# A change to a kernel

A Trainium2 kernel in raw Bass for eight cores. Each change is traced through the code before it is run; then its result is given, and at the end why.

## The inputs

From the reference program:

~~~python
kernel_name = 'mk_adj_resnorm_d1_adj_r2_9a4e15'
_drawn_inputs = setup_inputs
def setup_inputs(seed: int=0):
    np.random.seed(seed)
    _w = jnp.asarray
    def _rec_inputs():
        import jax
        import jax.numpy as jnp
        _gk = jax.random.key(seed)
        x = 7.22e-05 + 1 * jax.random.normal(jax.random.fold_in(_gk, 1), (128, 128, 512), jnp.float32)
        _a = jax.random.bernoulli(jax.random.fold_in(_gk, 2), 0.03125, (128, 128, 128))
        _a = jnp.logical_or(_a, jnp.eye(128, dtype=bool))
        adj = _a.astype(jnp.int32)
        return (x, adj)
    x, adj = _rec_inputs()
    def _L0_gnn_setup():
        import jax, jax.numpy as jnp
        import numpy as np
        import math
        D_MODEL = 512
        N_HEADS = 16
        D_HEAD = D_MODEL // N_HEADS
        B, S = (4, 1024)
        key = jax.random.key(seed)
        ks = jax.random.split(key, 10)
        x = jax.random.normal(ks[0], (B, S, D_MODEL), dtype=jnp.float32)
        mask = jax.random.randint(ks[1], (B, S, S), 0, 2, dtype=jnp.int32)
        eye = jnp.eye(S, dtype=jnp.int32)[None]
        mask = jnp.maximum(mask, eye)
        std = 1.0 / math.sqrt(D_MODEL)
        Wq = jax.random.normal(ks[2], (D_MODEL, D_MODEL), dtype=jnp.float32) * std
        Wk = jax.random.normal(ks[3], (D_MODEL, D_MODEL), dtype=jnp.float32) * std
        Wv = jax.random.normal(ks[4], (D_MODEL, D_MODEL), dtype=jnp.float32) * std
        Wo = jax.random.normal(ks[5], (D_MODEL, D_MODEL), dtype=jnp.float32) * std
        bq = jnp.zeros((D_MODEL,), dtype=jnp.float32)
        bk = jnp.zeros((D_MODEL,), dtype=jnp.float32)
        bv = jnp.zeros((D_MODEL,), dtype=jnp.float32)
        bo = jnp.zeros((D_MODEL,), dtype=jnp.float32)
        return {'x': x, 'mask': mask, 'Wq': Wq, 'bq': bq, 'Wk': Wk, 'bk': bk, 'Wv': Wv, 'bv': bv, 'Wo': Wo, 'bo': bo}
    _L0_gnn_all = _L0_gnn_setup()
    _L0_gnn_in = {k: v for k, v in _L0_gnn_all.items() if k in ('Wq', 'bq', 'Wk', 'bk', 'Wv', 'bv', 'Wo', 'bo')}
    del _L0_gnn_all
    return {'x': x, 'adj': adj, 'L0_gnn_Wq': _L0_gnn_in['Wq'], 'L0_gnn_bq': _L0_gnn_in['bq'], 'L0_gnn_Wk': _L0_gnn_in['Wk'], 'L0_gnn_bk': _L0_gnn_in['bk'], 'L0_gnn_Wv': _L0_gnn_in['Wv'], 'L0_gnn_bv': _L0_gnn_in['bv'], 'L0_gnn_Wo': _L0_gnn_in['Wo'], 'L0_gnn_bo': _L0_gnn_in['bo']}
def setup_inputs(seed=0):
    import zlib
    import numpy as np
    out = dict(_drawn_inputs(seed))
    spreads = {'L0_gnn_bq': (0.0, 0.1),
     'L0_gnn_bk': (0.0, 0.1),
     'L0_gnn_bv': (0.0, 0.1),
     'L0_gnn_bo': (0.0, 0.1)}
    factors = {}
    for name, (base, spread) in spreads.items():
        noise = np.random.default_rng([zlib.crc32(name.encode()), seed]).standard_normal(out[name].shape)
        drawn = base * np.exp(spread * noise) if base else spread * noise
        out[name] = jnp.asarray(drawn.astype(out[name].dtype))
    for name, factor in factors.items():
        out[name] = (out[name] * factor).astype(out[name].dtype)
    return out
~~~

## The kernel

This version passes the check below.

~~~python
from contextlib import ExitStack
import concourse.bass as bass
import numpy as np
from concourse import mybir
ALU = mybir.AluOpType
ACT = mybir.ActivationFunctionType
F32 = mybir.dt.float32
F32R = mybir.dt.float32r
I32 = mybir.dt.int32
AX_X = mybir.AxisListType.X
NCORES = 8
P = 128
GB = 4
DH = 32
MASKED = -3.0e38
EPS = 1e-5
def gnn_attention(nc, xT, x, adj, Wk, Wq, Wv, Wo, bkqv, bo, out):
    NB, S, D = x.shape
    KC = D // P
    H = D // DH
    HC = H // KC
    TOK = GB * S
    NG = NB // GB
    SCALE = float(DH) ** -0.5
    assert S == P and KC == GB == HC == 4 and NB % GB == 0 and NG >= 2 and NG % 2 == 0
    NU = NG * KC
    K, Q, V, O = range(4)
    A, B = range(2)
    ROW_SLOTS = 8
    V_SLOTS = 7
    OT_SLOTS = 6
    LAST = NU - 1
    FINAL = NB - GB
    WARM_UP = 10
    with ExitStack() as ctx:
        def sb(name, shape, dt=F32):
            return ctx.enter_context(nc.sbuf_tensor(name, shape, dt))
        def bank(name, shape):
            return ctx.enter_context(nc.psum_tensor(name, shape, F32))
        def sem(name):
            return ctx.enter_context(nc.semaphore(name))
        w_hi = [sb(f"w{w}_hi", [P, KC, D], F32R) for w in "kqvo"]
        w_lo = [sb(f"w{w}_lo", [P, KC, D], F32R) for w in "kqvo"]
        x_raw = sb("x_raw", [P, 2, TOK])
        w_raw = sb("w_raw", [P, D])
        xT_hi = [sb(f"xT_hi{i}", [P, KC, TOK], F32R) for i in range(2)]
        xT_lo = [sb(f"xT_lo{i}", [P, KC, TOK], F32R) for i in range(2)]
        k_all = sb("k_all", [P, 2, TOK])
        q_all = sb("q_all", [P, 2, TOK])
        v = sb("v", [P, V_SLOTS, D])
        probs = [sb(f"probs{i}", [P, H, S]) for i in range(2)]
        probsT = sb("probsT", [P, H, S])
        oT_hi = sb("oT_hi", [P, OT_SLOTS, TOK], F32R)
        oT_lo = sb("oT_lo", [P, OT_SLOTS, TOK], F32R)
        rows = sb("rows", [P, ROW_SLOTS, D])
        adj_in = sb("adj_in", [P, GB, S], I32)
        mask_add = sb("mask_add", [P, 2, GB, S])
        ident = sb("ident", [P, P])
        ident_r = sb("ident_r", [P, P], F32R)
        bias_cols = sb("bias_cols", [P, 3 * KC])
        bo_all = sb("bo_all", [P, D])
        neg_max = sb("neg_max", [P, 2, H])
        exp_sum = sb("exp_sum", [P, 2, H])
        inv_sum = sb("inv_sum", [P, 2, H])
        moments = sb("moments", [P, GB, 6])
        mean_var = sb("mean_var", [P, GB, 2])
        var_eps = sb("var_eps", [P, GB])
        rstd = sb("rstd", [P, GB])
        shift = sb("shift", [P, GB])
        minus_mean = sb("minus_mean", [P, GB])
        minus_half = sb("minus_half", [P, 2])
        eps = sb("eps", [P, 2])
        scores = bank("scores", [P, HC, GB * S])
        pT_bank = [bank(f"pT_bank{i}", [P, HC * S]) for i in range(2)]
        kq_bank = bank("kq_bank", [P, TOK])
        oy_bank = bank("oy_bank", [P, TOK])
        x_loaded = [[sem(f"x{i}_loaded{c}") for c in range(KC)] for i in range(2)]
        w_loaded = [[sem(f"w{w}_loaded{i}") for i in range(KC)] for w in "kqvo"]
        biases_loaded, bo_loaded = sem("biases_loaded"), sem("bo_loaded")
        adj_loaded = [sem(f"adj_loaded{i}") for i in range(GB)]
        rows_loaded = [sem(f"rows_loaded{i}") for i in range(ROW_SLOTS)]
        rows_stored = [sem(f"rows_stored{i}") for i in range(ROW_SLOTS)]
        cleared, ident_ready = sem("cleared"), sem("ident_ready")
        w_hi_ready = [sem(f"w{w}_hi_ready") for w in "kqvo"]
        w_lo_ready = [sem(f"w{w}_lo_ready") for w in "kqvo"]
        xT_hi_ready = sem("xT_hi_ready")
        xT_lo_first, xT_lo_ready = sem("xT_lo_first"), sem("xT_lo_ready")
        k_done, k_ready = sem("k_done"), sem("k_ready")
        q_done, q_ready = sem("q_done"), sem("q_ready")
        scores_done, masked, max_ready = sem("scores_done"), sem("masked"), sem("max_ready")
        exp_ready, inv_ready, probs_ready = sem("exp_ready"), sem("inv_ready"), sem("probs_ready")
        pT_done, pT_ready = sem("pT_done"), sem("pT_ready")
        mask_ready, v_done, v_ready = sem("mask_ready"), sem("v_done"), sem("v_ready")
        o_done, o_hi_ready, o_lo_ready = sem("o_done"), sem("o_hi_ready"), sem("o_lo_ready")
        y_done, bo_added, y_added = sem("y_done"), sem("bo_added"), sem("y_added")
        moments_ready, mean_ready = sem("moments_ready"), sem("mean_ready")
        var_ready, rstd_ready, normed = sem("var_ready"), sem("rstd_ready"), sem("normed")
        rows_hi_ready, rows_lo_ready = sem("rows_hi_ready"), sem("rows_lo_ready")
        minus_ready, shift_ready, final_normed = sem("minus_ready"), sem("shift_ready"), sem("final_normed")
        def w_staged(w, i):
            if w == V:
                return probs[1][:, HC * i:HC * (i + 1), :].rearrange("p h k -> p (h k)")
            if w < V and i < 2:
                return probs[0][:, HC * (2 * i + w):HC * (2 * i + w + 1), :].rearrange("p h k -> p (h k)")
            if w < V:
                return rows[:, GB, :] if (w, i) == (Q, 3) else v[:, GB + 2 * (i - 2) + w, :]
            return (rows[:, GB + 1, :], x_raw[:, 0, :], x_raw[:, 1, :], w_raw[:])[i]
        def bias(w, c):
            return bias_cols[:, KC * w + c:KC * w + c + 1]
        def x_staged(g, c):
            if g == 0:
                return probsT[:, HC * c:HC * (c + 1), :].rearrange("p h q -> p (h q)")
            return rows[:, c, :] if g == 1 else x_raw[:, c % 2, :]
        def v_batch(u, slot):
            r = u % KC
            if u < 2:
                b = 2 * u + slot
            elif r == 3:
                b = u + 2 + slot
            elif (r, slot) in ((0, A), (2, B)):
                b = u + 3 - r // 2
            else:
                return None
            return b if b < NB else None
        def o_batch(u, slot):
            r = u % KC
            if u >= KC and (r == 1 or (r, slot) in ((0, B), (2, A))):
                return u - 4 + (r == 2 or (r, slot) == (1, B))
            return None
        def o_batches(u):
            return [o_batch(u, slot) for slot in (A, B) if o_batch(u, slot) is not None]
        def o_bank(b, slot=None):
            if b < FINAL - 1:
                return pT_bank[slot][:]
            return (oy_bank[:], kq_bank[:])[b - FINAL + 1] if b <= FINAL else scores[:, b - FINAL - 1, :]
        def oT_cells(u):
            return oT_hi[:, u % OT_SLOTS, :], oT_lo[:, u % OT_SLOTS, :]
        def row_parts(b):
            return xT_hi[NG % 2][:, b - FINAL, :], xT_lo[NG % 2][:, b - FINAL, :]
        def ot_bank(u, half=None):
            if half == 1:
                return scores[:, HC - 1, :]
            return kq_bank[:] if 0 < u < LAST - 1 else oy_bank[:]
        def ot_cols(half):
            return slice(0, TOK) if half is None else slice(half * TOK // 2, (half + 1) * TOK // 2)
        def qk_bank(u, which):
            return oy_bank if which == Q else kq_bank
        def row_slot(b):
            return b % ROW_SLOTS
        def row_uses(b):
            return b // ROW_SLOTS + 1
        def row_cells(b):
            return rows[:, row_slot(b), :]
        def heads(i):
            return slice(HC * i, HC * (i + 1))
        def upto(eng, semaphore, count):
            if count > 0:
                eng.wait_ge(semaphore, count)
        def splits_x(u):
            g, r = u // KC + 1, u % KC
            if not 2 <= g < NG or r > 1:
                return []
            return [(g, 2 * r), (g, 2 * r + 1)]
        block = ctx.enter_context(nc.Block())
        @block.sync
        def _(sp):
            def load_x(g, c):
                if g == 2 and c < 2:
                    sp.wait_ge(w_lo_ready[O], c + 2)
                elif g >= 2:
                    sp.wait_ge(xT_lo_ready, KC * (g - 2) + c - 1)
                sp.dma_start(x_staged(g, c), xT[g, c]).then_inc(x_loaded[g % 2][c], 16)
            def load_weight(w, dram, i):
                sp.dma_start(w_staged(w, i), dram[i]).then_inc(w_loaded[w][i], 16)
            def load_adj(b):
                upto(sp, mask_ready, b - GB + 1)
                sp.dma_start(adj_in[:, b % GB, :], adj[b]).then_inc(adj_loaded[b % GB], 16)
            def load_rows(b):
                if b < GB:
                    sp.wait_ge(xT_lo_first, KC + b + 1)
                elif b < GB + 2:
                    sp.wait_ge(*((w_lo_ready[Q], KC) if b == GB else (w_lo_ready[O], 1)))
                upto(sp, rows_stored[row_slot(b)], 16 * (row_uses(b) - 1))
                sp.dma_start(row_cells(b), x[b]).then_inc(rows_loaded[row_slot(b)], 16)
            def store(b):
                if FINAL <= b < NB - 1:
                    sp.wait_ge(final_normed, b - FINAL + 1)
                else:
                    sp.wait_ge(normed, min(b, FINAL) + 1)
                sp.dma_start(out[b], row_cells(b)).then_inc(rows_stored[row_slot(b)], 16)
            load_weight(K, Wk, 0)
            for c in range(KC):
                load_x(0, c)
            load_weight(Q, Wq, 0)
            load_weight(K, Wk, 1)
            load_weight(Q, Wq, 1)
            sp.dma_start(bias_cols[:], bkqv).then_inc(biases_loaded, 16)
            for b in range(GB):
                load_adj(b)
            for i in range(KC):
                load_weight(V, Wv, i)
            load_weight(K, Wk, 2)
            load_weight(Q, Wq, 2)
            load_weight(K, Wk, 3)
            load_weight(Q, Wq, 3)
            for c in range(KC):
                load_x(1, c)
            for i in range(KC):
                load_weight(O, Wo, i)
            for b in range(GB, 2 * GB):
                load_adj(b)
            sp.dma_start(bo_all[:], bo.partition_broadcast(P)).then_inc(bo_loaded, 16)
            for b in range(GB):
                load_rows(b)
            load_x(2, 0)
            load_x(2, 1)
            for u in range(3, NU):
                if u >= KC and u + 4 < NB:
                    load_adj(u + 4)
                for b in o_batches(u - 1):
                    store(b)
                for g, c in splits_x(u):
                    if c < 2:
                        load_x(g, c + 2)
                    elif g + 1 < NG:
                        load_x(g + 1, c - 2)
                if u + 1 < FINAL:
                    load_rows(u + 1)
                elif u + 1 == FINAL:
                    for b in range(FINAL, NB):
                        load_rows(b)
            for b in range(FINAL, NB):
                store(b)
            for slot in range(ROW_SLOTS):
                sp.wait_ge(rows_stored[slot], 16 * len(range(slot, NB, ROW_SLOTS)))
        @block.gpsimd
        def _(pool):
            def w_low(w, i):
                pool.wait_ge(w_hi_ready[w], i + 1)
                nc.gpsimd.tensor_tensor(w_lo[w][:, i, :], w_staged(w, i), w_hi[w][:, i, :].bitcast(F32),
                                        ALU.subtract).then_inc(w_lo_ready[w], 1)
            def xT_low(g, c):
                pool.wait_ge(xT_hi_ready, KC * g + c + 1)
                nc.gpsimd.tensor_tensor(xT_lo[g % 2][:, c, :], x_staged(g, c),
                                        xT_hi[g % 2][:, c, :].bitcast(F32),
                                        ALU.subtract).then_inc(xT_lo_ready, 1)
            def mask(b):
                g, i = divmod(b, GB)
                pool.wait_ge(adj_loaded[i], 16 * (g + 1))
                upto(pool, masked, KC * KC * (g - 1))
                nc.gpsimd.tensor_scalar(mask_add[:, g % 2, i, :], adj_in[:, i, :], 0.0, MASKED,
                                        ALU.is_equal, ALU.mult).then_inc(mask_ready, 1)
            def add_bo(b):
                if b == 0:
                    pool.wait_ge(bo_loaded, 16)
                pool.wait_ge(rows_loaded[row_slot(b)], 16 * row_uses(b))
                nc.gpsimd.tensor_tensor(row_cells(b), row_cells(b), bo_all[:],
                                        ALU.add).then_inc(bo_added, 1)
            def inverse_deviation(b):
                cell = slice(b % GB, b % GB + 1)
                pool.wait_ge(mean_ready, b + 1)
                nc.gpsimd.tensor_tensor(var_eps[:, cell], mean_var[:, b % GB, 1:2], eps[:, :1],
                                        ALU.add).then_inc(var_ready, 1)
                pool.wait_ge(var_ready, b + 1)
                nc.gpsimd.tensor_tensor(rstd[:, cell], var_eps[:, cell], minus_half[:, :1],
                                        ALU.pow).then_inc(rstd_ready, 1)
            def final_scales(b):
                two = slice(b % GB, b % GB + 2)
                pool.wait_ge(mean_ready, b + 2)
                nc.gpsimd.tensor_tensor(var_eps[:, two], mean_var[:, two, 1], eps[:],
                                        ALU.add).then_inc(var_ready, 2)
                nc.gpsimd.tensor_scalar(minus_mean[:, two], mean_var[:, two, 0], -1.0, None,
                                        ALU.mult).then_inc(minus_ready, 1)
                pool.wait_ge(var_ready, b + 2)
                nc.gpsimd.tensor_tensor(rstd[:, two], var_eps[:, two], minus_half[:],
                                        ALU.pow).then_inc(rstd_ready, 2)
                pool.wait_ge(minus_ready, (b - FINAL) // 2 + 1)
                pool.wait_ge(rstd_ready, b + 2)
                nc.gpsimd.tensor_tensor(shift[:, two], minus_mean[:, two], rstd[:, two],
                                        ALU.mult).then_inc(shift_ready, 2)
            nc.gpsimd.memset(ident[:], 0.0).then_inc(cleared, 1)
            pool.wait_ge(cleared, 1)
            nc.gpsimd.affine_select(out=ident[:], in_=ident[:], compare_op=ALU.not_equal, fill=1.0, base=0,
                                    pattern=[[-1, P]], channel_multiplier=1).then_inc(ident_ready, 1)
            pool.wait_ge(ident_ready, 1)
            nc.gpsimd.tensor_copy(ident_r[:], ident[:]).then_inc(ident_ready, 1)
            nc.gpsimd.memset(minus_half[:], -0.5).then_inc(cleared, 1)
            nc.gpsimd.memset(eps[:], EPS).then_inc(cleared, 1)
            for b in range(GB):
                mask(b)
            pool.wait_ge(cleared, 3)
            for u in range(1, NU):
                for b in o_batches(u - 1):
                    inverse_deviation(b)
                if u == 2:
                    for i in range(KC):
                        w_low(O, i)
                if u < KC:
                    mask(u + GB - 1)
                if u == KC - 1:
                    mask(u + GB)
                if u >= KC and u + 4 < NB:
                    mask(u + 4)
                for g, c in splits_x(u):
                    xT_low(g, c)
                for b in o_batches(u + 1) if u < FINAL else ():
                    add_bo(b)
                if u == FINAL:
                    for b in range(FINAL - 3, NB):
                        add_bo(b)
            final_scales(FINAL)
            final_scales(FINAL + 2)
        @block.scalar
        def _(act):
            def w_high(w, i):
                act.wait_ge(w_loaded[w][i], 16)
                nc.scalar.activation(w_hi[w][:, i, :], w_staged(w, i), ACT.Copy).then_inc(w_hi_ready[w], 1)
            def xT_high(g, c):
                act.wait_ge(x_loaded[g % 2][c], 16 * (g // 2 + 1))
                upto(act, q_done, KC * (g - 1))
                nc.scalar.activation(xT_hi[g % 2][:, c, :], x_staged(g, c), ACT.Copy).then_inc(xT_hi_ready, 1)
            def k_out(u):
                c = u % KC
                act.wait_ge(k_done, u + 1)
                upto(act, scores_done, u - 1)
                nc.scalar.activation(k_all[:, u % 2, :], kq_bank[:],
                                     ACT.Identity, bias=bias(K, c)).then_inc(k_ready, 1)
            def exps(u, i):
                two = u % 2
                act.wait_ge(max_ready, GB * u + i + 1)
                for h in range(HC * i, HC * (i + 1)):
                    last = nc.scalar.activation(probs[two][:, h, :], probs[two][:, h, :], ACT.Exp,
                                                bias=neg_max[:, two, h:h + 1],
                                                accum_out=exp_sum[:, two, h:h + 1])
                last.then_inc(exp_ready, 1)
            def probsT_out(u, i):
                act.wait_ge(pT_done, GB * u + i + 1)
                if u == 0:
                    act.wait_ge(xT_lo_first, KC)
                upto(act, o_done, u)
                nc.scalar.activation(probsT[:, heads(i), :].rearrange("p h q -> p (h q)"), pT_bank[i % 2][:],
                                     ACT.Copy).then_inc(pT_ready, 1)
            def oT_high(u, half=None):
                cols = ot_cols(half)
                act.wait_ge(o_done, u + 1 + (half or 0))
                upto(act, y_done, GB * ((u - OT_SLOTS) // KC + 1))
                nc.scalar.activation(oT_cells(u)[0][:, cols], ot_bank(u, half)[:, cols], ACT.Identity,
                                     bias=bias(V, u % KC)).then_inc(o_hi_ready, 1)
            def rows_high(b):
                act.wait_ge(bo_added, b + 1)
                act.wait_ge(q_done, FINAL)
                nc.scalar.activation(row_parts(b)[0], row_cells(b), ACT.Copy).then_inc(rows_hi_ready, 1)
            def final_result(b):
                cell = slice(b % GB, b % GB + 1)
                act.wait_ge(rows_lo_ready, b - FINAL + 1)
                act.wait_ge(shift_ready, b - FINAL + 1)
                nc.scalar.activation(row_cells(b), o_bank(b), ACT.Identity, bias=shift[:, cell],
                                     scale=rstd[:, cell]).then_inc(final_normed, 1)
            w_high(K, 0)
            for c in range(KC):
                xT_high(0, c)
            w_high(Q, 0)
            w_high(K, 1)
            w_high(Q, 1)
            act.wait_ge(biases_loaded, 16)
            k_out(0)
            w_high(V, 0)
            w_high(V, 1)
            w_high(V, 2)
            k_out(1)
            w_high(V, 3)
            w_high(K, 2)
            w_high(Q, 2)
            w_high(K, 3)
            for i in range(GB):
                exps(0, i)
            w_high(Q, 3)
            k_out(2)
            for i in range(GB):
                probsT_out(0, i)
            for i in range(GB):
                exps(1, i)
                xT_high(1, i)
            k_out(3)
            oT_high(0)
            for u in range(2, LAST):
                for g, c in splits_x(u):
                    xT_high(g, c)
                if u == FINAL + 1:
                    for b in range(FINAL, NB):
                        rows_high(b)
                if u > 2:
                    k_out(u + 1)
                for i in range(GB):
                    probsT_out(u - 1, i)
                if u < LAST - 1:
                    oT_high(u - 1)
                exps(u, 0)
                exps(u, 1)
                if u == LAST - 1:
                    oT_high(u - 1)
                exps(u, 2)
                exps(u, 3)
                if u == 2:
                    for i in range(KC):
                        w_high(O, i)
            probsT_out(LAST - 1, 0)
            probsT_out(LAST - 1, 1)
            exps(LAST, 0)
            probsT_out(LAST - 1, 2)
            probsT_out(LAST - 1, 3)
            exps(LAST, 1)
            oT_high(LAST - 1)
            exps(LAST, 2)
            exps(LAST, 3)
            for i in range(GB):
                probsT_out(LAST, i)
            oT_high(LAST, 0)
            oT_high(LAST, 1)
            for b in range(FINAL, NB - 1):
                final_result(b)
        @block.vector
        def _(dve):
            def w_low(w, i):
                dve.wait_ge(w_hi_ready[w], i + 1)
                nc.vector.tensor_tensor(w_lo[w][:, i, :], w_staged(w, i), w_hi[w][:, i, :].bitcast(F32),
                                        ALU.subtract).then_inc(w_lo_ready[w], 1)
            def xT_low(g, c):
                dve.wait_ge(xT_hi_ready, KC * g + c + 1)
                nc.vector.tensor_tensor(xT_lo[g % 2][:, c, :], x_staged(g, c),
                                        xT_hi[g % 2][:, c, :].bitcast(F32),
                                        ALU.subtract).then_inc(xT_lo_first, 1)
            def q_out(u):
                c = u % KC
                dve.wait_ge(q_done, u + 1)
                upto(dve, scores_done, u - 1)
                nc.vector.tensor_scalar(q_all[:, u % 2, :], qk_bank(u, Q)[:], bias(Q, c), SCALE,
                                        ALU.add, ALU.mult).then_inc(q_ready, 1)
            def masked_scores(u, i):
                g = u // KC
                if u % KC == 0:
                    dve.wait_ge(mask_ready, GB * g + i + 1)
                dve.wait_ge(scores_done, u + 1)
                if (u, i) == (0, 0):
                    dve.wait_ge(w_lo_ready[K], 2)
                    dve.wait_ge(w_lo_ready[Q], 2)
                if (u, i) == (1, 0):
                    dve.wait_ge(w_lo_ready[V], KC)
                upto(dve, pT_done, GB * (u - 2) + i + 1)
                nc.vector.tensor_tensor(probs[u % 2][:, heads(i), :],
                                        scores[:, :, i * S:(i + 1) * S],
                                        mask_add[:, g % 2, i, :].unsqueeze(1).broadcast_to([P, HC, S]),
                                        ALU.add).then_inc(masked, 1)
            def maxima(u, i):
                two = u % 2
                dve.wait_ge(masked, GB * u + i + 1)
                nc.vector.tensor_reduce(neg_max[:, two, heads(i)], probs[two][:, heads(i), :], axis=AX_X,
                                        op=ALU.max, negate=True).then_inc(max_ready, 1)
            def masked_maxima(u, i):
                masked_scores(u, i)
                masked_scores(u, i + 1)
                maxima(u, i)
                maxima(u, i + 1)
            def normalise(u, i):
                two = u % 2
                dve.wait_ge(exp_ready, GB * u + i + 1)
                nc.vector.reciprocal(inv_sum[:, two, heads(i)], exp_sum[:, two, heads(i)]).then_inc(inv_ready, 1)
                dve.wait_ge(inv_ready, GB * u + i + 1)
                nc.vector.tensor_tensor(probs[two][:, heads(i), :], probs[two][:, heads(i), :],
                                        inv_sum[:, two, heads(i)].unsqueeze(2).broadcast_to([P, HC, S]),
                                        ALU.mult).then_inc(probs_ready, 1)
            def oT_low(u, half=None):
                cols = ot_cols(half)
                dve.wait_ge(o_hi_ready, u + 1 + (half or 0))
                hi, lo = oT_cells(u)
                nc.vector.scalar_tensor_tensor(lo[:, cols], ot_bank(u, half)[:, cols], bias(V, u % KC),
                                               hi[:, cols].bitcast(F32), ALU.add,
                                               ALU.subtract).then_inc(o_lo_ready, 1)
            def v_out(b, slot):
                dve.wait_ge(v_done, b + 1)
                upto(dve, o_done, KC * ((b - V_SLOTS) // GB + 1))
                if b in (GB, GB + 2):
                    dve.wait_ge(w_lo_ready[K], 3 + (b - GB) // 2)
                if b == GB + 1:
                    dve.wait_ge(w_lo_ready[Q], 3)
                nc.vector.tensor_copy(v[:, b % V_SLOTS, :], pT_bank[slot][:]).then_inc(v_ready, 1)
            def residual(b, slot=None):
                dve.wait_ge(y_done, b + 1)
                dve.wait_ge(bo_added, b + 1)
                nc.vector.tensor_tensor(row_cells(b), o_bank(b, slot), row_cells(b),
                                        ALU.add).then_inc(y_added, 1)
            def rows_low(b):
                dve.wait_ge(rows_hi_ready, b - FINAL + 1)
                hi, lo = row_parts(b)
                nc.vector.tensor_tensor(lo, row_cells(b), hi.bitcast(F32),
                                        ALU.subtract).then_inc(rows_lo_ready, 1)
            def moments_of(b):
                if b < FINAL:
                    dve.wait_ge(y_added, b + 1)
                    nc.vector.bn_stats(moments[:, b % GB, :], row_cells(b)).then_inc(moments_ready, 1)
                else:
                    dve.wait_ge(y_done, b + 1)
                    nc.vector.bn_stats(moments[:, b % GB, :], o_bank(b)).then_inc(moments_ready, 1)
            def mean_and_variance(b):
                dve.wait_ge(moments_ready, b + 1)
                nc.vector.bn_aggr(mean_var[:, b % GB, :], moments[:, b % GB, :]).then_inc(mean_ready, 1)
            def result(b):
                cell = b % GB
                dve.wait_ge(rstd_ready, b + 1)
                nc.vector.tensor_scalar(row_cells(b), row_cells(b) if b < FINAL else o_bank(b), mean_var[:, cell, 0:1],
                                        rstd[:, cell:cell + 1], ALU.subtract, ALU.mult).then_inc(normed, 1)
            def evict(u, slot):
                if v_batch(u, slot) is not None:
                    v_out(v_batch(u, slot), slot)
                if o_batch(u, slot) is not None:
                    residual(o_batch(u, slot), slot)
            w_low(K, 0)
            for c in range(KC):
                xT_low(0, c)
            w_low(Q, 0)
            w_low(K, 1)
            w_low(Q, 1)
            dve.wait_ge(biases_loaded, 16)
            q_out(0)
            for i in range(KC):
                w_low(V, i)
            masked_maxima(0, 0)
            masked_maxima(0, 2)
            w_low(K, 2)
            q_out(1)
            normalise(0, 0)
            evict(0, A)
            normalise(0, 1)
            w_low(Q, 2)
            normalise(0, 2)
            evict(0, B)
            normalise(0, 3)
            w_low(K, 3)
            masked_maxima(1, 0)
            masked_maxima(1, 2)
            q_out(2)
            normalise(1, 0)
            evict(1, A)
            normalise(1, 1)
            w_low(Q, 3)
            normalise(1, 2)
            evict(1, B)
            normalise(1, 3)
            for c in range(KC):
                xT_low(1, c)
            oT_low(0)
            for u in range(2, LAST):
                for b in o_batches(u - 1):
                    moments_of(b)
                    mean_and_variance(b)
                for b in o_batches(u - 1):
                    result(b)
                if u == FINAL + 1:
                    for b in range(FINAL, NB):
                        rows_low(b)
                if u < LAST - 1:
                    q_out(u + 1)
                    masked_maxima(u, 0)
                    oT_low(u - 1)
                    masked_maxima(u, 2)
                    normalise(u, 0)
                    evict(u, A)
                    normalise(u, 1)
                    evict(u, B)
                    normalise(u, 2)
                    normalise(u, 3)
            masked_maxima(LAST - 1, 0)
            masked_maxima(LAST - 1, 2)
            q_out(LAST)
            oT_low(LAST - 2)
            normalise(LAST - 1, 0)
            normalise(LAST - 1, 1)
            masked_scores(LAST, 0)
            masked_scores(LAST, 1)
            maxima(LAST, 0)
            residual(FINAL - 1)
            maxima(LAST, 1)
            normalise(LAST - 1, 2)
            normalise(LAST - 1, 3)
            masked_maxima(LAST, 2)
            moments_of(FINAL - 1)
            mean_and_variance(FINAL - 1)
            oT_low(LAST - 1)
            normalise(LAST, 0)
            result(FINAL - 1)
            normalise(LAST, 1)
            normalise(LAST, 2)
            normalise(LAST, 3)
            oT_low(LAST, 0)
            oT_low(LAST, 1)
            for b in range(FINAL, NB):
                moments_of(b)
                mean_and_variance(b)
            result(NB - 1)
        @block.tensor
        def _(pe):
            def three_passes(dst, left, right, ready=None, chunks=range(KC)):
                for c in chunks:
                    if ready is not None:
                        ready(c)
                    for a, b in ((0, 0), (0, 1), (1, 0)):
                        last = nc.tensor.matmul(dst, left[a](c), right[b](c), start=(c == 0 and a == b),
                                                stop=(c == KC - 1 and a == 1))
                return last
            def x_ready(g, c):
                if g < 2:
                    pe.wait_ge(xT_lo_first, KC * g + c + 1)
                else:
                    pe.wait_ge(xT_lo_ready, KC * (g - 2) + c + 1)
            def project(u, which, done, chunks=range(KC)):
                g, m = divmod(u, KC)
                def ready(c):
                    if u < KC:
                        pe.wait_ge(w_lo_ready[which], m + 1)
                    x_ready(g, c)
                last = three_passes(qk_bank(u, which)[:],
                                    [lambda c: w_hi[which][:, m, P * c:P * (c + 1)],
                                     lambda c: w_lo[which][:, m, P * c:P * (c + 1)]],
                                    [lambda c: xT_hi[g % 2][:, c, :], lambda c: xT_lo[g % 2][:, c, :]],
                                    ready if m == 0 or g == 0 else None, chunks)
                if KC - 1 in chunks:
                    last.then_inc(done, 1)
            def k_of(u):
                upto(pe, k_ready, u)
                if u >= 4:
                    pe.wait_ge(o_lo_ready, u - 2)
                project(u, K, k_done)
            def q_of(u):
                upto(pe, q_ready, u)
                if u == 3:
                    pe.wait_ge(o_lo_ready, 1)
                project(u, Q, q_done)
            def v_of(b, u, slot):
                g, cols = b // GB, slice(b % GB * S, (b % GB + 1) * S)
                upto(pe, pT_ready, GB * (u - 1) + 3 + slot)
                def ready(c):
                    if b == 0:
                        pe.wait_ge(w_lo_ready[V], c + 1)
                    x_ready(g, c)
                three_passes(pT_bank[slot][:],
                             [lambda c: xT_hi[g % 2][:, c, cols], lambda c: xT_lo[g % 2][:, c, cols]],
                             [lambda c: w_hi[V][:, c, :], lambda c: w_lo[V][:, c, :]],
                             ready if b % GB == 0 else None).then_inc(v_done, 1)
            def scores_of(u):
                pe.wait_ge(k_ready, u + 1)
                pe.wait_ge(q_ready, u + 1)
                upto(pe, masked, GB * u)
                for i in range(GB):
                    cols = slice(i * S, (i + 1) * S)
                    for j in range(HC):
                        head = slice(DH * j, DH * (j + 1))
                        last = nc.tensor.matmul(scores[:, j, cols], q_all[head, u % 2, cols], k_all[head, u % 2, cols],
                                                start=True, stop=True, tile_position=(DH * j, 0))
                last.then_inc(scores_done, 1)
            def probs_transposed(u, i):
                pe.wait_ge(probs_ready, GB * u + i + 1)
                if i >= 2:
                    pe.wait_ge(pT_ready, GB * u + i - 1)
                elif v_batch(u, i) is not None:
                    pe.wait_ge(v_ready, v_batch(u, i) + 1)
                elif u < LAST - 1 and o_batch(u, i) is not None:
                    pe.wait_ge(y_added, o_batch(u, i) + 1)
                else:
                    upto(pe, pT_ready, GB * (u - 1) + 3 + i)
                for j in range(HC):
                    last = nc.tensor.transpose(pT_bank[i % 2][:, j * S:(j + 1) * S],
                                               probs[u % 2][:, HC * i + j, :], ident[:])
                last.then_inc(pT_done, 1)
            def attention_out(u, half=None):
                g, c = divmod(u, KC)
                pe.wait_ge(v_ready, GB * (g + 1))
                if u == 0:
                    pe.wait_ge(q_ready, 3)
                else:
                    pe.wait_ge(o_lo_ready, u)
                    pe.wait_ge(k_ready, min(u + 3, NU))
                if u == LAST - 1:
                    pe.wait_ge(y_added, FINAL)
                for i in range(GB) if half is None else (2 * half, 2 * half + 1):
                    pe.wait_ge(pT_ready, GB * u + i + 1)
                    for j in range(HC):
                        h = HC * c + j
                        last = nc.tensor.matmul(ot_bank(u, half)[DH * j:DH * (j + 1), i * S:(i + 1) * S],
                                                v[:, (GB * g + i) % V_SLOTS, DH * h:DH * (h + 1)],
                                                probsT[:, HC * i + j, :],
                                                start=True, stop=True, tile_position=(0, DH * j))
                last.then_inc(o_done, 1)
            def output_projection(b, slot=None, chunks=range(KC)):
                g, cols = b // GB, slice(b % GB * S, (b % GB + 1) * S)
                def ready(c):
                    if b == 0:
                        pe.wait_ge(w_lo_ready[O], c + 1)
                    pe.wait_ge(o_lo_ready, KC * g + c + 1 + (b >= NB - GB // 2 and c == KC - 1))
                last = three_passes(o_bank(b, slot),
                                    [lambda c: oT_cells(KC * g + c)[0][:, cols],
                                     lambda c: oT_cells(KC * g + c)[1][:, cols]],
                                    [lambda c: w_hi[O][:, c, :], lambda c: w_lo[O][:, c, :]],
                                    ready if b % GB == 0 or b >= FINAL else None, chunks)
                if KC - 1 in chunks:
                    last.then_inc(y_done, 1)
            def fill(u, slot):
                if v_batch(u, slot) is not None:
                    v_of(v_batch(u, slot), u, slot)
                if o_batch(u, slot) is not None:
                    upto(pe, pT_ready, GB * (u - 1) + 3 + slot)
                    output_projection(o_batch(u, slot), slot)
            def keep_clock(count):
                for _ in range(count):
                    nc.tensor.matmul(scores[:, 0, :P], ident[:], ident[:], start=True, stop=True)
            def add_rows(b):
                pe.wait_ge(ident_ready, 2)
                pe.wait_ge(rows_lo_ready, b - FINAL + 1)
                for part in row_parts(b):
                    nc.tensor.matmul(o_bank(b), ident_r[:], part, start=False, stop=False)
            pe.wait_ge(ident_ready, 1)
            keep_clock(WARM_UP)
            for c in range(KC):
                project(0, K, k_done, (c,))
                keep_clock((2, 1, 1, 0)[c])
            q_of(0)
            k_of(1)
            scores_of(0)
            q_of(1)
            fill(0, A)
            fill(0, B)
            for u in range(1, LAST):
                k_of(u + 1)
                if u == 2:
                    attention_out(0)
                probs_transposed(u - 1, 0)
                probs_transposed(u - 1, 1)
                if u in (1, LAST - 1):
                    scores_of(u)
                    probs_transposed(u - 1, 2)
                    probs_transposed(u - 1, 3)
                    q_of(u + 1)
                else:
                    q_of(u + 1)
                    probs_transposed(u - 1, 2)
                    probs_transposed(u - 1, 3)
                    scores_of(u)
                if u > 1:
                    attention_out(u - 1)
                if u == LAST - 1:
                    scores_of(LAST)
                fill(u, A)
                fill(u, B)
            probs_transposed(LAST - 1, 0)
            probs_transposed(LAST - 1, 1)
            pe.wait_ge(o_lo_ready, LAST - 1)
            output_projection(FINAL, None, (0, 1))
            probs_transposed(LAST - 1, 2)
            probs_transposed(LAST - 1, 3)
            attention_out(LAST - 1)
            pe.wait_ge(masked, GB * NU)
            for b in range(FINAL + 1, NB):
                output_projection(b, None, (0, 1))
            for b in range(FINAL, NB):
                output_projection(b, None, (2,))
            for i in range(GB):
                probs_transposed(LAST, i)
            attention_out(LAST, 0)
            attention_out(LAST, 1)
            for b in range(FINAL, NB):
                add_rows(b)
            for b in range(FINAL, NB):
                output_projection(b, None, (3,))
def kernel(x, adj, L0_gnn_Wq, L0_gnn_bq, L0_gnn_Wk, L0_gnn_bk, L0_gnn_Wv, L0_gnn_bv, L0_gnn_Wo, L0_gnn_bo):
    import concourse.bacc as bacc
    from concourse.bass_utils import run_bass_kernel_spmd
    x, adj = np.asarray(x), np.asarray(adj)
    NB, S, D = x.shape
    per_core, KC = NB // NCORES, D // P
    def column_blocks(w):
        return np.asarray(w).reshape(KC, P, KC, P).transpose(2, 1, 0, 3).reshape(KC, P, D)
    def row_chunks(w):
        return np.asarray(w).reshape(KC, P, D)
    def columns(b):
        return np.asarray(b).reshape(KC, P).T
    shared = {
        "Wk": column_blocks(L0_gnn_Wk), "Wq": column_blocks(L0_gnn_Wq),
        "Wv": row_chunks(L0_gnn_Wv), "Wo": row_chunks(L0_gnn_Wo),
        "bkqv": np.concatenate([columns(b) for b in (L0_gnn_bk, L0_gnn_bq, L0_gnn_bv)], axis=1),
        "bo": np.asarray(L0_gnn_bo),
    }
    maps = []
    for core in range(NCORES):
        own = slice(core * per_core, (core + 1) * per_core)
        xT = x[own].reshape(per_core // GB, GB * S, KC, P).transpose(0, 2, 3, 1)
        arrays = {"xT": xT, "x": x[own], "adj": adj[own], **shared}
        maps.append({name: np.ascontiguousarray(a) for name, a in arrays.items()})
    nc = bacc.Bacc("TRN2", target_bir_lowering=False, num_devices=1)
    args = [nc.dram_tensor(name, a.shape, mybir.dt.from_np(a.dtype), kind="ExternalInput").ap()
            for name, a in maps[0].items()]
    args.append(nc.dram_tensor("result", (per_core, S, D), F32, kind="ExternalOutput").ap())
    gnn_attention(nc, *args)
    r = run_bass_kernel_spmd(nc, maps, core_ids=list(range(NCORES)))
    return np.concatenate([r.results[c]["result"] for c in range(NCORES)], axis=0)
~~~

## The check

Each version is built for the chip and then run in the instruction-level simulator with its race detector on. The run must end, and the outputs must be finite and agree with the reference within bounds. A version can fail by a data race, a semaphore race, a deadlock, NaN or inf, wrong values, a read of memory that it has not written, or a refusal by the build. The simulator fills memory that was never written with NaN and refuses most reads of bytes that still belong to an earlier tile. The race detector takes semaphore waits and drains, with what follows from them, as order. Queue order serves between TensorE's matmuls and transposes, except in the row-tile case below; on another engine it does not order a compute instruction's write after an earlier compute instruction's read, whatever the distance. It also counts as data races, when nothing orders them, two engines on one PSUM bank and 32-partition quadrant, reads included; two matmuls from different row tiles of one tiling mode into one bank and quadrant; and two Pool instructions in which different Q7 cores both read or both write the same 16 partitions, the cores being counted from each operand's start partition. A wait on an engine's compute instruction covers its earlier compute instructions. Most reads of SBUF or PSUM bytes last written under another tensor's name are refused, padding included.

## Change 1, to the kernel above

~~~diff
--- before.py
+++ after.py
@@ -393,7 +393,7 @@
                     k_out(u + 1)
                 for i in range(GB):
                     probsT_out(u - 1, i)
-                if u < LAST - 1:
+                if 2 < u < LAST - 1:
                     oT_high(u - 1)
                 exps(u, 0)
                 exps(u, 1)
@@ -558,11 +558,17 @@
                 if u == FINAL + 1:
                     for b in range(FINAL, NB):
                         rows_low(b)
-                if u < LAST - 1:
+                if u == 2:
+                    masked_maxima(u, 0)
+                    masked_maxima(u, 2)
+                    q_out(u + 1)
+                    oT_low(u - 1)
+                elif u < LAST - 1:
                     q_out(u + 1)
                     masked_maxima(u, 0)
                     oT_low(u - 1)
                     masked_maxima(u, 2)
+                if u < LAST - 1:
                     normalise(u, 0)
                     evict(u, A)
                     normalise(u, 1)
@@ -734,7 +740,7 @@
                     attention_out(0)
                 probs_transposed(u - 1, 0)
                 probs_transposed(u - 1, 1)
-                if u in (1, LAST - 1):
+                if u in (1, 2, LAST - 1):
                     scores_of(u)
                     probs_transposed(u - 1, 2)
                     probs_transposed(u - 1, 3)
~~~

### Trace

1. The diff, hunk by hunk.
- ScalarE, the `u` loop: the guard on `oT_high(u - 1)` goes from `u < LAST - 1` to `2 < u < LAST - 1`. This touches oT_hi, kq_bank and `o_hi_ready`.
- VectorE: at u = 2 the order becomes both `masked_maxima`, then `q_out(3)`, then `oT_low(1)`. This touches probs[0], scores, neg_max, oy_bank, q_all, kq_bank, `masked`, `max_ready`, `q_ready` and `o_lo_ready`. The other trips keep their order.
- TensorE: at u = 2 `scores_of(2)` moves ahead of the second pair of transposes and `q_of(3)`.

2. Constants: NB = 16 per core, NG = 4, NU = 16, LAST = 15, FINAL = 12.

3. TensorE at u = 2.
- `k_of(3)` needs `k_ready` 3. `attention_out(0)` needs `v_ready` 4, `q_ready` 3, `k_ready` 3 and `pT_ready` 1 to 4. All of these come from work before VectorE's and ScalarE's u = 2 trips, or from `k_out(2)`.
- Does the earlier `scores_of(2)` overwrite scores still being read? It waits for `masked` 8, which covers every masked read of units 0 and 1. Its operands come under `k_ready` 3 and `q_ready` 3. This closes.
- `q_of(3)` writes oy_bank after `q_ready` 3 and `o_lo_ready` 1, so the reads by `q_out(2)` and `oT_low(0)` are done.

4. VectorE at u = 2.
- `masked_scores(2, i)` writes probs[0] after `scores_done` 3 and `pT_done` i + 1, so the unit 0 transposes have read it.
- `maxima` waits for `masked` 9 to 12. The moved `q_out(3)` waits for `q_done` 4 and `scores_done` 2 before it writes q_all slot 1, last read by scores of unit 1.
- Does putting `q_out(3)` after the maxima form a cycle? TensorE issues `scores_of(2)` first and it needs only `q_ready` 3, so there is none.

5. ScalarE at u = 2.
- `splits_x(2)` gives g = 1, hence nothing, and `u > 2` is false. `probsT_out(1, i)` waits for `pT_done` 5 to 8 and `o_done` 1.
- The guard is then `2 < 2`, which is false. `exps(2, 0)` and `exps(2, 1)` follow, and `if u == LAST - 1` is false at 2. `exps(2, 2)`, `exps(2, 3)` and the four `w_high(O, i)` end the trip.
- Is `oT_high(1)` called elsewhere? The calls are `oT_high(0)` before the loop, `oT_high(u - 1)` for u = 3 to 13 (units 2 to 12), u = 14 (unit 13), `oT_high(LAST - 1)` (unit 14), and the two halves of unit 15. Unit 1 has none, so its increment of `o_hi_ready` is gone.

6. Who waits on it? VectorE's `oT_low(1)` runs `dve.wait_ge(o_hi_ready, u + 1 + (half or 0))`, which is 2. After `oT_high(0)` the semaphore stands at 1. The next increment can only come from `oT_high(2)`, in ScalarE's trip u = 3.

7. Can ScalarE reach `oT_high(2)`?
- At u = 3 it first meets `k_out(4)`, with `act.wait_ge(k_done, u + 1)`, that is 5.
- The fifth `k_done` comes from `k_of(4)`, first in TensorE's trip u = 3. That has `if u >= 4: pe.wait_ge(o_lo_ready, u - 2)`, that is 2.
- `o_lo_ready` stands at 1 from `oT_low(0)`, and its second increment is `oT_low(1)`.
- The ring is therefore VectorE on `o_hi_ready` 2, ScalarE on `k_done` 5 and TensorE on `o_lo_ready` 2. No other engine increments any of these.

8. Is the ring reached?
- TensorE finishes u = 2. `attention_out(1)` needs `o_lo_ready` 1, `k_ready` 4 (from `k_out(3)`, before ScalarE's loop) and `pT_ready` 5 to 8.
- `fill(2, A)` does nothing. `fill(2, B)` projects batch 4 with `pT_ready` 8 and `xT_lo_first` 5 to 8, all supplied before VectorE's loop.
- VectorE passes its maxima and `q_out(3)`, as `q_of(3)` has completed. ScalarE passes its exps, since `max_ready` reaches 12, and the Wo loads need nothing from the ring. All three engines arrive.

9. Does a race precede it? `attention_out(1)` writes kq_bank after `k_ready` 4, which covers the read in `k_out(3)`, and nobody reads it before the stop. The v_of(4) write to pT_bank[1] follows `pT_ready` 8, which covers the last ScalarE read of it. The moved accesses of steps 3 and 4 are ordered, so no earlier fault appears.

10. Weighing: the reordering is sound, but the eviction of unit 1 has lost its high half and the increment with it. The unwritten oT_hi data would matter only later. The three-engine wait is met on every schedule, so a deadlock is forecast as the first failure.

Verdict before the run: it deadlocks (chance of passing: 2 in 100).

### Result

The version deadlocked.

~~~text
DeadlockException: Deadlock detected!
simulate(): machine quiescent with 17 timeline(s) still parked — deadlock:
  core 0 I-107: parked on SemWait { wait: SyncWait { sync_type: semaphore, id: 158, ant_name: Some("xT_lo_ready"), wait_mode: sem_ge_imm, wait_value: Some(1), wait_reg: None }, receive_overhead_ns: 0 }
  core 0 I-1217: parked on SemWait { wait: SyncWait { sync_type: semaphore, id: 175, ant_name: Some("o_hi_ready"), wait_mode: sem_ge_imm, wait_value: Some(2), wait_reg: None }, receive_overhead_ns: 7 }
  core 0 I-233: parked on SemWait { wait: SyncWait { sync_type: semaphore, id: 164, ant_name: Some("masked"), wait_mode: sem_ge_imm, wait_value: Some(16), wait_reg: None }, receive_overhead_ns: 35 }
  core 0 I-2360: parked on SemWait { wait: SyncWait { sync_type: semaphore, id: 176, ant_name: Some("o_lo_ready"), wait_mode: sem_ge_imm, wait_value: Some(2), wait_reg: None }, receive_overhead_ns: 12 }
[cut]
~~~

## Trying a fix

Steps 5 to 7 found it: `o_hi_ready` 2 and `o_lo_ready` 2 in the message are VectorE's and TensorE's waits in that ring. The narrowed guard removed `oT_high(1)`; a repair must supply it once, and ScalarE's existing later position suits the delayed `oT_low(1)`.

~~~diff
--- before.py
+++ after.py
@@ -398,5 +398,5 @@
                 exps(u, 0)
                 exps(u, 1)
-                if u == LAST - 1:
+                if u in (2, LAST - 1):
                     oT_high(u - 1)
                 exps(u, 2)
~~~

`oT_high(1)` now runs after `exps(2, 1)`. It needs `o_done` 2 from `attention_out(1)`, which does not depend on `oT_low(1)`. The maxima for `exps(2, 2)` and `exps(2, 3)` precede `oT_low(1)`, so no new ring appears. Every unit again gets its high half, in order. `k_of(4)` still waits for `o_lo_ready` 2 before rewriting kq_bank. The remaining risk is a later fault hidden by the deadlock; the traced bank and slot reuse shows none. Chance of passing: 95 in 100.

The patched version passed the check.

The run confirms that supplying `oT_high(1)` on ScalarE removes the deadlock and that no fault hidden behind it fails the check; the patched version was not run on a chip. The patch cures the fault and keeps every reordering of the change. `exps(2, 2)` and `exps(2, 3)` again queue behind the wait for `o_done` 2, as they did before change 1; `exps(2, 0)` and `exps(2, 1)` do not. A call after `exps(2, 3)` would be another place.

## Why change 1 failed

The deciding rule comes from the code: a `wait_ge` needs its count produced without depending on that wait. Before the change, the guard `if u < LAST - 1:` let `oT_high(u - 1)` run at u = 2, behind nothing that needs `oT_low(1)`, so the eviction of unit 1 always came before the fifth K projection, `k_of(4)`. The Trainium skill on debugging hangs lists an unsatisfiable set of semaphore waits as a cause of kernel hangs, so a chip would hang too (not run).

The trace in hindsight. Step 5 decided it by listing every `oT_high` call and finding none for unit 1. Steps 6 and 7 turned that into the ring, and step 8 showed that all three engines reach it. The `k_done` side of the ring is not in the printed part of the message. The trace did not mention the stops at `masked` 16 and `xT_lo_ready` 1, which are likely consequences of the ring. The pass of the patched version supports steps 3 and 4 on the earlier `scores_of(2)` and the later `q_out(3)`, which it keeps. Two details are false, without effect on the verdict. Step 3 gives `attention_out(0)` a wait for `k_ready` 3, but that wait stands in the `else` branch for u > 0; `k_of(3)`, issued before it, has already waited for that count. Step 8 says that all the counts of `fill(2, B)` are supplied before VectorE's loop. That holds for `xT_lo_first` 5 to 8, but `pT_ready` 8 comes from `probsT_out(1, 3)` in ScalarE's trip u = 2, which is reached without the ring.

To carry over. When a call inside an unrolled engine loop is moved by changing its guard, list the trips on which each copy of the call runs. Then check that every unit still gets its increments (here one, or two for the halves of the last unit) before the wait that counts them.
